# A change to a kernel

A Trainium2 kernel in raw Bass. Each change is traced through the code before it is run; then its result is given, and at the end why.

## The inputs

From the reference program:

~~~python
kernel_name = 'mk_prb_d1_jaxref_r4_4ffff2'
~~~

The reference program's inputs, by name, type and shape:

~~~text
L0_attn_x: float32 [16, 512, 256]
L0_attn_log_lambda: float32 [64]
L0_attn_B_w: float32 [64, 256]
L0_attn_C_w: float32 [256, 64]
L0_attn_D_skip: float32 [256]
L0_attn_ssm_norm_w: float32 [256]
L0_attn_ffn_norm_w: float32 [256]
L0_attn_w1: float32 [688, 256]
L0_attn_w2: float32 [256, 688]
L0_attn_w3: float32 [688, 256]
L0_ffn_gate_w: float32 [32, 256]
L0_ffn_gate_bias: float32 [32]
L0_ffn_w_gate: float32 [32, 128, 256]
L0_ffn_w_up: float32 [32, 128, 256]
L0_ffn_w_down: float32 [32, 256, 128]
L0_ffn_sh_gate: float32 [256, 256]
L0_ffn_sh_up: float32 [256, 256]
L0_ffn_sh_down: float32 [256, 256]
~~~

## The kernel

This version passes the check below. Parts that the changes do not touch are left out, as marked.

~~~python
from contextlib import ExitStack
import concourse.bass as bass
from concourse import mybir
P = 128
F32 = mybir.dt.float32
BF16 = mybir.dt.bfloat16
U32 = mybir.dt.uint32
ALU = mybir.AluOpType
ACT = mybir.ActivationFunctionType
AX_X = mybir.AxisListType.X
ds = bass.ds
D = 256
DC = D // P
N_STATE = 64
D_FF = 688
FT = -(-D_FF // P)
E = 32
NG = 8
EG = E // NG
TOP_GROUPS = 4
K = 8
INNER = 128
SHARED = 256
# ... lines 24 to 27 left out
ROW = D + E
GT = 4
G = GT * P
class Steps:
    def __init__(self, eng, sem):
        self.eng, self.sem, self.n = eng, sem, 0
    def done(self, ins):
        ins.then_inc(self.sem, 1)
        self.n += 1
    def wait(self):
        self.eng.wait_ge(self.sem, self.n)
def build(nc, x, log_lambda, BT, CT, D_skip, ssm_w, ssm_w_col, ffn_w_col, w13T, w2T, gateT, gate_bias, wexp,
          shguT, shdT, out):
    T = x.shape[0]
    NT = T // P
    GROUPS = T // G
    HALVES = 2
    HT = NT // HALVES
    HW = HT * E
    HALF_ROWS = HT * K * P
    NTILE = NT * K + E
    ALL = NTILE // 2
    NSLOT = NTILE * P
    SAME = -(-(HALF_ROWS - E * (2 * P - 1)) // (2 * P))
    OWN = -(-(HALF_ROWS - E * (P - 1)) // P)
    FIRST_HALF = HT * K + E
    LATE_SAME = -(-(HALF_ROWS - E * P - E * (2 * P - 1)) // (2 * P))
    LATE_PAIRS_AT = NTILE - 2 * LATE_SAME
    TE_C = -(-NTILE // P)
    RING = 4
    CH = FT + SHARED // P
    FULL = (FT - 1) * P
    REST = D_FF - FULL
# ... lines 61 to 66 stand in the diff
    assert GROUPS == 16 and NT == 64 and CH == 8 and ALL % 2 == 0 and FIRST_HALF % 2 == 0
    sorted_rows = nc.dram_tensor("sorted_rows", [NSLOT, ROW], F32).ap()
# ... lines 69 to 74 left out
    with ExitStack() as ctx:
        def sb(name, shape, dt=F32):
            return ctx.enter_context(nc.sbuf_tensor(name, shape, dt))
        def sem(name):
            return ctx.enter_context(nc.semaphore(name))
# ... lines 80 to 82 left out
        AT_X = 11264
        AT_ROWS = AT_X + 4 * GT * D
        assert AT_ROWS + HT * ROW == E * WEXP
        xr = [big[:, AT_X + j * GT * D:AT_X + (j + 1) * GT * D].rearrange("p (t d) -> p t d", d=D) for j in range(4)]
        xe = sb("xe", [P, HT * ROW])
        rows_of = [big[:, AT_ROWS:].rearrange("p (t w) -> p t w", w=ROW), xe[:, :].rearrange("p (t w) -> p t w", w=ROW)]
# ... lines 89 to 97 left out
        w13 = sb("w13", [P, 2, DC, FULL])
        w13_last = sb("w13_last", [P, DC, UP_AT + REST])
        w2 = sb("w2", [P, FT, D])
        shgu = sb("shgu", [P, 2, DC, SHARED])
        shd = sb("shd", [P, SHARED // P, D])
        bT = sb("bT", [P, DC, N_STATE])
        cT = sb("cT", [2 * N_STATE, D])
        gT = sb("gT", [P, DC, E])
        skip_w = sb("skip_w", [P, D])
        ssmw_col = sb("ssmw_col", [P, DC])
        ffnw_col = sb("ffnw_col", [P, DC])
        bias_row = sb("bias_row", [P, E])
        loglam = sb("loglam", [2 * N_STATE, 1])
        lam = sb("lam", [2 * N_STATE, 1])
        lam_b = sb("lam_b", [2 * N_STATE, GH])
# ... lines 113 to 121 stand in the diff
        te_row = sb("te_row", [1, 2 * NTILE], U32)
        te_u = sb("te_u", [P, 2, TE_C], U32)
# ... lines 124 to 131 left out
        at = [0]
        def scratch(n):
            at[0] += n
            assert at[0] <= AT_X
# ... lines 136 to 144 stand in the diff
        ne, base, ones_e, full_f, full, expert_i = (scratch(E) for _ in range(6))
        (two_f, two, odd, apart, cut, apart_part, cut_part, endt, end_odd, held, shared_at, left, tiles_f, single,
# ... lines 147 to 152 left out
        den = scratch(HT)
        te_cmp = scratch(TE_C * E).rearrange("p (c e) -> p c e", e=E)
        te_f = scratch(TE_C)
        tile_f = scratch(TE_C)
        tile_u = scratch(TE_C).bitcast(U32)
# ... lines 158 to 164 stand in the diff
        def scores_of(h):
            return te(scores)[:, h * HT:(h + 1) * HT, :]
        ARENA = 9472
        arena = sb("arena", [P, ARENA])
        at[0] = 0
# ... lines 170 to 176 left out
        x1 = take(GT * D).rearrange("p (t d) -> p t d", d=D)
# ... lines 178 to 189 stand in the diff
        at[0] = 0
# ... lines 191 to 194 left out
        at[0] = at_zT
# ... lines 196 to 199 left out
        part_late = [big[:, (1 + j) * GT * D:(2 + j) * GT * D].rearrange("p (t d) -> p t d", d=D) for j in range(3)]
# ... lines 201 to 206 stand in the diff
        pool_step = sem("pool_step")
# ... lines 208 to 212 left out
        a0_xn_dve = sem("a0_xn_dve")
        a0_xn_act = sem("a0_xn_act")
        a0_xposed = sem("a0_xposed")
        a0_xT_ready = sem("a0_xT_ready")
        a0_products_ready = sem("a0_products_ready")
        a0_lT_ready = sem("a0_lT_ready")
        a0_logits_ready = sem("a0_logits_ready")
        logits_kept = sem("logits_kept")
        ms_x_ready = sem("ms_x_ready")
# ... lines 222 to 234 stand in the diff
        xn_ready = sem("xn_ready")
# ... lines 236 to 241 left out
        rinv_stored = sems("rinv_stored", HALVES)
# ... lines 243 to 246 left out
        x1_ready = sem("x1_ready")
# ... lines 248 to 254 left out
        h_made = sem("h_made")
# ... lines 256 to 279 left out
        part_loaded = sems("part_loaded", RING)
# ... lines 281 to 287 stand in the diff
        def state_rows(half):
            return slice(half * N_STATE, (half + 1) * N_STATE)
# ... lines 290 to 314 left out
        def results_stored(eng, pairs):
            for q in range(RING):
                eng.wait_ge(ey_stored[q], 16 * len(range(q, pairs, RING)))
# ... lines 318 to 333 stand in the diff
                             (ssmw_row, ssm_w.partition_broadcast(P)),
# ... lines 335 to 342 stand in the diff
                             (w2[:, 0:FT - 1, :], w2T[0:FULL, :].rearrange("(f p) d -> p f d", p=P)),
# ... lines 344 to 350 stand in the diff
                    sp.dma_start(rinv_b[state_rows(half), g % 2, :],
                                 rinv_rows[g * GT + 2 * half:g * GT + 2 * half + 2, :].rearrange("t p -> (t p)")
                                 .partition_broadcast(N_STATE)).then_inc(rinv_loaded[g % 2], 16)
# ... lines 354 to 363 stand in the diff
                sp.wait_ge(te_stored, 16)
# ... lines 365 to 367 left out
            def load_wexp(lo, hi):
                sp.dma_start(big[:, lo:hi], wexp[:, lo:hi]).then_inc(wexp_loaded, 16)
# ... lines 370 to 372 left out
            for g in range(FIRST - 1):
# ... lines 374 to 377 left out
                if g + 2 == FIRST:
# ... lines 379 to 388 stand in the diff
            def load_rows(n):
                sp.dma_start(rows[n % RING], pair_rows(sorted_rows, n)).then_inc(rows_loaded[n % RING], 16)
# ... lines 391 to 397 left out
            def load_wexp_over_rows(j):
                sp.wait_ge(scattered[0][j], 16 * K * PIECE)
                load_wexp(AT_ROWS + j * PIECE * ROW, AT_ROWS + (j + 1) * PIECE * ROW)
            sp.wait_ge(x_used, FIRST)
            sp.wait_ge(xposed, FIRST)
            for j in range(PIECES - 1):
                load_wexp_over_rows(j)
            sp.wait_ge(xT_ready, FIRST + 1)
            sp.dma_start(kept_xT, xT.rearrange("p c n -> p (c n)")).then_inc(xT_stored, 16)
            sp.wait_ge(x_used, FIRST + 1)
# ... lines 408 to 451 left out
            sp.dma_start(part_of(FIRST), group_rows(parts, FIRST)).then_inc(part_reloaded, 16)
# ... lines 453 to 466 left out
        @block.gpsimd
# ... lines 468 to 495 stand in the diff
                            out_offset=bass.IndirectOffsetOnAxis(ap=slots[:, half * HT + t, k:k + 1], axis=0),
                            in_=rows_of[half][:, t, :], in_offset=None).then_inc(scattered[half][t // PIECE], 16)
# ... lines 498 to 510 left out
        def _(act):
            step = Steps(act, act_step)
            act.dma_start(gT[:, :, :], gateT).then_inc(router_loaded, 16)
            act.wait_ge(consts_made, 1)
            def a0_std(g):
                act.wait_ge(var_ready, g + 1)
                nc.scalar.activation(rstd[:, g * GT:(g + 1) * GT], mv[:, g * GT:(g + 1) * GT, 1], ACT.Sqrt,
# ... lines 518 to 524 stand in the diff
                last.then_inc(a0_xn_act, 1)
            def xn_a0(g):
                return rows_of[g // 8][:, g % 8 * GT:(g % 8 + 1) * GT, 0:D]
# ... lines 528 to 538 stand in the diff
                nc.scalar.activation(rinv[:, of_half], rinv[:, of_half], ACT.Sqrt, bias=rms_eps[:, :]
                                     ).then_inc(rms_x_ready, 1)
            def a0_keep_rinv(half):
                act.wait_ge(a0_logits_ready, 8 * (half + 1))
                nc.scalar.activation(rinvT[:, half, :], ps[0:HT, 7, 2 * P:3 * P], ACT.Copy).then_inc(rinvT_ready, 1)
# ... lines 544 to 546 left out
            def a0_keep_logits(g):
# ... lines 548 to 569 stand in the diff
                    last = nc.scalar.activation(xT[:, c, :], ps[:, c, :], ACT.Copy)
                last.then_inc(xT_ready, 1)
            def rms_z(n):
                act.wait_ge(x1_ready, n + 1)
                for t in range(GT):
                    last = nc.scalar.activation(z[:, t, :], x1[:, t, :], ACT.Square, accum_out=ssz[:, t:t + 1])
                step.done(last)
                step.wait()
                nc.scalar.activation(ssz[:, :], ssz[:, :], ACT.Sqrt, bias=rms_eps[:, :], scale=1.0 / D
                                     ).then_inc(rms_z_ready, 1)
# ... lines 580 to 584 left out
            def gate_tile(g, s):
                c = CH * g + s
                act.wait_ge(gu_ready, c + 1)
                if c >= 2:
                    act.wait_ge(h_made, c - 1)
# ... lines 590 to 592 left out
            def act_group(g, more):
                for s in range(CH):
# ... lines 595 to 597 left out
                    if more and s == 5:
# ... lines 599 to 611 stand in the diff
                act_group(g, True)
            def rT_copy(n):
                act.wait_ge(rposed, n + 1)
                nc.scalar.activation(rT[n % 2], ps[:, n % 2, :], ACT.Copy).then_inc(rT_ready, 1)
# ... lines 616 to 643 left out
        def _(dve):
            step = Steps(dve, dve_step)
            tt, tsc = nc.vector.tensor_tensor, nc.vector.tensor_scalar
            def do(ins):
                step.done(ins)
                step.wait()
            def a0_stats(g):
                dve.wait_ge(x_loaded[g % 4], 16 * (g // 4 + 1))
                for t in range(GT):
                    last = nc.vector.bn_stats(bn6[:, g % 2, t, :], xr[g % 4][:, t, :])
                do(last)
                for t in range(GT):
                    last = nc.vector.bn_aggr(mv[:, g * GT + t, :], bn6[:, g % 2, t, :])
                do(last)
                dve.sem_inc(var_ready, 1)
            def normalise(dst, src, g, tiles):
                for t in range(tiles):
                    i = g * GT + t
                    last = tsc(dst[:, t, :], src[:, t, :], rstd[:, i:i + 1], nmr[:, i:i + 1], ALU.mult, ALU.add)
                return last
            def a0_normalise(g):
                of_g = slice(g * GT, (g + 1) * GT)
                dve.wait_ge(std_ready, g + 1)
                do(nc.vector.reciprocal(rstd[:, of_g], rstd[:, of_g]))
# ... lines 668 to 675 stand in the diff
                tt(rinv[:, of_half], rinv[:, of_half], rstd[:, of_half], ALU.mult).then_inc(ms_x_ready, 1)
            def a0_inverse(half):
                of_half = slice(half * HT, (half + 1) * HT)
# ... lines 679 to 696 stand in the diff
                tt(hi01, v[0], v[1], ALU.max)
# ... lines 698 to 717 left out
            def r_top8(b):
# ... lines 719 to 721 left out
                for j in range(8):
# ... lines 723 to 743 stand in the diff
                    do(nc.vector.tensor_copy(full_u, ne))
                else:
# ... lines 746 to 752 stand in the diff
                    nc.vector.tensor_copy(single, tiles_u)
# ... lines 754 to 762 left out
            def bases_first():
# ... lines 764 to 781 stand in the diff
                tt(single, single, two, ALU.subtract)
# ... lines 783 to 789 stand in the diff
                do(tt(base, base, held, ALU.add))
# ... lines 791 to 796 left out
            def r_slot_table(half):
# ... lines 798 to 802 left out
                do(tt(wt, wt, table, ALU.add))
# ... lines 804 to 823 stand in the diff
                          ends.unsqueeze(1).to_broadcast([P, TE_C, E]), ALU.is_ge))
# ... lines 825 to 847 left out
                dve.sem_inc(te_ready, 1)
            def r_choice(half, k):
# ... lines 850 to 858 left out
                    r_mask()
# ... lines 860 to 884 stand in the diff
                    normalise(xn_late, x_of(g), g, GT).then_inc(xn_ready, 1)
            def bu_scale(n):
                dve.wait_ge(rinv_loaded[n % 2], 32 * (n // 2 + 1))
                dve.wait_ge(bu_ready, n + 1)
                tt(bu, ps[:, 0, 0:GH], rinv_b[:, n % 2, :], ALU.mult).then_inc(bu_scaled, 1)
            def scan(n):
                dve.wait_ge(bu_scaled, n + 1)
                do(nc.vector.tensor_tensor_scan(hs[state_rows(0), :], lam_b[state_rows(0), :], bu[state_rows(0), :], 0.0,
                                                ALU.mult, ALU.add))
                nc.vector.tensor_copy(carried[state_rows(1), :], hs[state_rows(0), GH - 1:GH]).then_inc(carry_ready, 1)
                dve.wait_ge(carry_ready, n + 1)
                nc.vector.tensor_tensor_scan(hs[state_rows(1), :], lam_b[state_rows(1), :], bu[state_rows(1), :],
                                             carried[state_rows(1), :], ALU.mult, ALU.add).then_inc(hs_ready, 1)
            def make_x1(n):
# ... lines 899 to 965 left out
            def finish_tiles():
                tiles = range((GROUPS - 1) * GT, NT)
                for i in tiles:
                    combine(i)
                dve.wait_ge(down_done, CH * GROUPS)
                for t, i in enumerate(tiles):
                    tt(gathered_at[place(i)][:, 0, :], gathered_at[place(i)][:, 0, :],
                       ps[:, 6 + t // 2, t % 2 * D:(t % 2 + 1) * D], ALU.add).then_inc(summed, 1)
            def dve_group(g, more):
                if more:
                    a1_norm(g + 1)
                for s in range(CH):
# ... lines 978 to 986 left out
                    if more and s == 4:
# ... lines 988 to 1017 stand in the diff
            experts = [[dve.alloc_register(f"dve_expert{j}_{k}") for k in range(4)] for j in range(3)]
# ... lines 1019 to 1075 left out
                dve_group(g, g + 1 < GROUPS)
        @block.tensor
# ... lines 1078 to 1120 stand in the diff
                        last = tp(ps[:, c, t * P:(t + 1) * P], src[:, t, c * P:(c + 1) * P], ident[:, :])
                last.then_inc(posed, 1)
            def transpose_x(n):
                if n > FIRST:
                    pe.wait_ge(xn_ready, n - FIRST)
                transpose_group(xn_of(n), xposed)
            def transpose_z(n):
                pe.wait_ge(z_ready, n + 1)
                transpose_group(z, zposed)
            def bu_product(n):
                pe.wait_ge(xT_ready, n + 1)
                for c in range(DC):
                    for half in range(2):
                        last = mm(ps[state_rows(half), 0, 0:GH], bT[:, c, :], xT[:, c, half_cols(half)],
                                  start=c == 0, stop=c == DC - 1)
                last.then_inc(bu_ready, 1)
            def y_product(n):
                pe.wait_ge(hs_ready, n + 1)
                for t in (0, 2, 1, 3):
                    at_n = state_rows(t // 2)
                    last = mm(ps[:, t // 2, (t % 2) * D:(t % 2 + 1) * D], hs[at_n, t % 2 * P:(t % 2 + 1) * P], cT[at_n, :],
                              start=True, stop=True)
                last.then_inc(y_ready, 1)
            def gu_product(g, s):
                c0 = CH * g + s
                if c0 >= 2:
                    pe.wait_ge(h_made, c0 - 1)
# ... lines 1148 to 1151 left out
                else:
                    src = xT if s < 2 else zT
                    w = shgu if s < 2 else w13
                    lo = P * (s if s < 2 else s - 2)
# ... lines 1156 to 1160 left out
            def down_product(g, s):
                c = CH * g + s
                pe.wait_ge(h_made, c + 1)
# ... lines 1164 to 1182 stand in the diff
                            pe.wait_ge(zT_reloaded, 16)
                    gu_product(g, s)
# ... lines 1185 to 1187 left out
                    if more and s == 2:
# ... lines 1189 to 1213 stand in the diff
            def load_offsets(n):
# ... lines 1215 to 1299 left out
~~~

## The check

Each version is built for the chip and then run in the instruction-level simulator with its race detector on. The run must end, and the outputs must be finite and agree with the reference within bounds. A version can fail by a data race, a semaphore race, a deadlock, NaN or inf, wrong values, a read of memory that it has not written, or a refusal by the build. The simulator fills memory that was never written with NaN and refuses most reads of bytes that still belong to an earlier tile. The race detector takes semaphore waits and drains, with what follows from them, as order. Queue order serves between TensorE's matmuls and transposes, except in the row-tile case below; on another engine it does not order a compute instruction's write after an earlier compute instruction's read, whatever the distance. It also counts as data races, when nothing orders them, two engines on one PSUM bank and 32-partition quadrant, reads included; two matmuls from different row tiles of one tiling mode into one bank and quadrant; and two Pool instructions in which different Q7 cores both read or both write the same 16 partitions, the cores being counted from each operand's start partition. A wait on an engine's compute instruction covers its earlier compute instructions. Most reads of SBUF or PSUM bytes last written under another tensor's name are refused, padding included.

## Change 1, to the kernel above

~~~diff
--- before.py
+++ after.py
@@ -61,6 +61,8 @@
     UP_AT = 64
     GH = G // 2
     FIRST = HT // GT
+    PICKED = float(2 ** 17 + 1)
+    GONE = -9e29
     LATE = range(FIRST, GROUPS)
     PIECES = 8
     PIECE = HT // PIECES
@@ -113,9 +115,8 @@
         rinv_b = sb("rinv_b", [2 * N_STATE, 2, GH])
         carried = sb("carried", [2 * N_STATE, 1])
         ident = sb("ident", [P, P])
-        before = sb("before", [P, P], BF16)
+        after = sb("after", [P, P], BF16)
         ones_bf = sb("ones_bf", [P, P], BF16)
-        zeros_bf = sb("zeros_bf", [P, P], BF16)
         ln_eps = sb("ln_eps", [P, 1])
         rms_eps = sb("rms_eps", [P, 1])
         slots = sb("slots", [P, NT, K], U32)
@@ -136,9 +137,9 @@
             return big[:, at[0] - n:at[0]]
         logits = scratch(NT * E)
         scores = scratch(NT * E)
-        sc, work, sel, table, wt = (scratch(HW) for _ in range(5))
+        sc, work, picked, table, wt = (scratch(HW) for _ in range(5))
         masked, slot_t, repl = table, table, work
-        sel_et = scratch(HW // 2).bitcast(BF16)
+        sel = scratch(HW // 2).bitcast(BF16)
         restart_et = scratch(256).bitcast(BF16)
         max8 = scratch(2 * 8 * K).rearrange("p (b t k) -> p b t k", b=2, k=K)
         top_slots = scratch(HT * K)
@@ -158,7 +159,7 @@
         pad_row = scratch(ROW)
         ssmw_row = wt[:, 0:D]
         hi01, lo01, hi23, lo23 = (work[:, k * HT * NG:(k + 1) * HT * NG] for k in range(4))
-        gs, rank, beats = (sel[:, k * HT * NG:(k + 1) * HT * NG] for k in range(3))
+        gs, rank, beats = (picked[:, k * HT * NG:(k + 1) * HT * NG] for k in range(3))
         gs_tg, rank_tg, beats_tg = (a.rearrange("p (t g) -> p t g", g=NG) for a in (gs, rank, beats))
         def te(a):
             return a.rearrange("p (t e) -> p t e", e=E)
@@ -178,12 +179,13 @@
         z = take(GT * D).rearrange("p (t d) -> p t d", d=D)
         at_zT = at[0]
         zT = take(DC * G).rearrange("p (c n) -> p c n", c=DC)
+        at_h = at[0]
         HR = 3
         h = [take(G) for _ in range(HR)]
         gate = [take(G) for _ in range(2)]
         part_early = [take(GT * D).rearrange("p (t d) -> p t d", d=D) for _ in range(2)]
         assert at[0] == ARENA
-        at[0] = at_zT
+        at[0] = at_h
         a0_xT = [take(DC * G).rearrange("p (c n) -> p c n", c=DC) for _ in range(2)]
         a0_lT = [take(P) for _ in range(2)]
         rinvT = take(2 * P)[0:HT, :].rearrange("p (h n) -> p h n", n=P)
@@ -201,6 +203,7 @@
         ps = ctx.enter_context(nc.psum_tensor("ps", [P, 8, 512], F32))
         x_loaded = sems("x_loaded", 4)
         router_loaded = sem("router_loaded")
+        small_loaded = sem("small_loaded")
         consts_loaded = sem("consts_loaded")
         consts_made = sem("consts_made")
         routing_consts_made = sem("routing_consts_made")
@@ -222,13 +225,15 @@
         scores_ready = sem("scores_ready")
         rms_x_ready = sem("rms_x_ready")
         bT_folded = sem("bT_folded")
+        skip_folded = sem("skip_folded")
+        lam_spread = sem("lam_spread")
         w13_folded = sem("w13_folded")
         lam_ready = sem("lam_ready")
-        sel_et_ready = sem("sel_et_ready")
+        sel_ready = sem("sel_ready")
         ranks_ready = sem("ranks_ready")
         ranks_used = sem("ranks_used")
         padded = sems("padded", 2)
-        routing_done = sem("routing_done")
+        slots_ready = sem("slots_ready")
         te_ready = sem("te_ready")
         te_stored = sem("te_stored")
         te_loaded = sem("te_loaded")
@@ -281,7 +286,11 @@
         summed = sem("summed")
         out_stored = sems("out_stored", DEEP)
         block = ctx.enter_context(nc.Block())
-        CONSTS = 19
+        SMALL = 10
+        CONSTS = 9
+        SLOT_PIECES = 4
+        SLOT_PIECE = HT // SLOT_PIECES
+        assert FIRST == 8
         WEXP_LOADS = 1 + 1 + PIECES
         def hidden_rows(s):
             return slice(0, P) if s < CH - 1 else slice(UP_AT, UP_AT + REST)
@@ -318,16 +327,20 @@
         def scattered_all(eng, half):
             for j in range(PIECES):
                 eng.wait_ge(scattered[half][j], 16 * K * PIECE)
+        def store_pads(eng, half):
+            lo, hi = ((OWN - 1, FIRST_HALF), (FIRST_HALF, LATE_PAIRS_AT))[half]
+            eng.dma_start(sorted_rows[lo * P:hi * P, :].rearrange("(t p) w -> p t w", p=P),
+                          pad_row.unsqueeze(1).to_broadcast([P, hi - lo, ROW])).then_inc(padded[half], 16)
         @block.sync
         def _(sp):
             def load_x(n, g):
                 sp.dma_start(xr[n % 4], group_rows(x, g)).then_inc(x_loaded[n % 4], 16)
             def load_x_a0(n):
                 if n >= 4:
-                    sp.wait_ge(a0_xn_dve, n - 3)
+                    sp.wait_ge(a0_xn_dve, min(n - 3, FIRST))
                     sp.wait_ge(a0_xn_act, n - 3)
                 load_x(n, n % GROUPS)
-            for n in range(GROUPS):
+            for n in range(6):
                 load_x_a0(n)
             for dst, src in ((bT[:, :, :], BT), (ssmw_col[:, :], ssm_w_col),
                              (skip_w[:, :], D_skip.partition_broadcast(P)),
@@ -335,8 +348,11 @@
                              (loglam[state_rows(0), :], log_lambda.rearrange("(n a) -> n a", a=1)),
                              (loglam[state_rows(1), :], log_lambda.rearrange("(n a) -> n a", a=1)),
                              (bias_row[:, :], gate_bias.partition_broadcast(P)),
-                             (cT[state_rows(0), :], CT), (cT[state_rows(1), :], CT), (ffnw_col[:, :], ffn_w_col),
-                             (shgu[:, :, :, :], shguT), (w13[:, 0, :, :], w13T[:, 0, :, 0:FULL]),
+                             (cT[state_rows(0), :], CT), (cT[state_rows(1), :], CT), (ffnw_col[:, :], ffn_w_col)):
+                sp.dma_start(dst, src).then_inc(small_loaded, 16)
+            for n in range(6, 11):
+                load_x_a0(n)
+            for dst, src in ((shgu[:, :, :, :], shguT), (w13[:, 0, :, :], w13T[:, 0, :, 0:FULL]),
                              (w13[:, 1, :, :], w13T[:, 1, :, 0:FULL]),
                              (w13_last[:, :, 0:REST], w13T[:, 0, :, FULL:]),
                              (w13_last[:, :, UP_AT:], w13T[:, 1, :, FULL:]),
@@ -344,7 +360,7 @@
                              (w2[rest_rows(0), FT - 1, :], w2T[FULL:, :]), (w2[rest_rows(1), FT - 1, :], w2T[FULL:, :]),
                              (shd[:, :, :], shdT)):
                 sp.dma_start(dst, src).then_inc(consts_loaded, 16)
-            for n in range(GROUPS, GROUPS + 4):
+            for n in range(11, 14):
                 load_x_a0(n)
             def load_rinv(g):
                 for half in range(2):
@@ -354,10 +370,10 @@
             sp.wait_ge(rinv_stored[0], 16)
             for g in range(2):
                 load_rinv(g)
+            for n in range(14, GROUPS + 4):
+                load_x_a0(n)
             sp.wait_ge(routing_consts_made, 1)
-            for k, (lo, hi) in enumerate(((OWN - 1, FIRST_HALF), (FIRST_HALF, LATE_PAIRS_AT))):
-                sp.dma_start(sorted_rows[lo * P:hi * P, :].rearrange("(t p) w -> p t w", p=P),
-                             pad_row.unsqueeze(1).to_broadcast([P, hi - lo, ROW])).then_inc(padded[k], 16)
+            store_pads(sp, 1)
             def turn_tile_experts():
                 sp.wait_ge(te_ready, 1)
                 sp.dma_start(te_dram.rearrange("k (p c) -> p k c", c=TE_C), te_u[:, :, :]).then_inc(te_stored, 16)
@@ -379,10 +395,9 @@
                     sp.wait_ge(rinv_stored[1], 16)
                 sp.wait_ge(bu_scaled, g + 1)
                 load_rinv(g + 2)
-                if g == 4:
+                if g == 5:
                     turn_tile_experts()
-                if g == 5:
-                    sp.wait_ge(routing_done, 2)
+                    sp.wait_ge(slots_ready, HALVES * SLOT_PIECES)
                     for k in range(2):
                         sp.wait_ge(padded[k], 16)
                     load_wexp(0, AT_X)
@@ -468,28 +483,45 @@
         def _(pool):
             step = Steps(pool, pool_step)
             step.done(nc.gpsimd.memset(ident[:, :], 0.0))
-            step.done(nc.gpsimd.memset(before[:, :], 1.0))
+            step.done(nc.gpsimd.memset(after[:, :], -1.0))
             nc.gpsimd.memset(ones_bf[:, :], 1.0)
-            nc.gpsimd.memset(zeros_bf[:, :], 0.0)
             nc.gpsimd.memset(w13_last[:, :, REST:UP_AT], 0.0)
             nc.gpsimd.memset(ln_eps[:, :], LN_EPS)
             nc.gpsimd.memset(rms_eps[:, :], RMS_EPS)
             step.wait()
             nc.gpsimd.affine_select(out=ident[:, :], in_=ident[:, :], compare_op=ALU.not_equal, fill=1.0, base=0,
                                     pattern=[[-1, P]], channel_multiplier=1)
-            nc.gpsimd.affine_select(out=before[:, :], in_=before[:, :], compare_op=ALU.is_gt, fill=0.0, base=0,
-                                    pattern=[[1, P]], channel_multiplier=-1).then_inc(consts_made, 1)
+            step.done(nc.gpsimd.affine_select(out=after[:, :], in_=after[:, :], compare_op=ALU.is_gt, fill=0.0, base=0,
+                                              pattern=[[-1, P]], channel_multiplier=1))
+            step.wait()
+            nc.gpsimd.affine_select(out=after[:, :], in_=after[:, :], compare_op=ALU.not_equal, fill=PICKED - 1, base=0,
+                                    pattern=[[-1, P]], channel_multiplier=1).then_inc(consts_made, 1)
             nc.gpsimd.memset(pad_row, 0.0)
+            step.done(nc.gpsimd.memset(lam_b[:, :], 1.0))
             step.done(nc.gpsimd.memset(restart_et, 1.0))
             nc.gpsimd.iota(tile_u, pattern=[[1, TE_C]], base=0, channel_multiplier=TE_C)
             nc.gpsimd.iota(expert_u, pattern=[[1, E]], base=0, channel_multiplier=0)
             step.wait()
             nc.gpsimd.memset(restart_et.rearrange("p (e t) -> p e t", t=HT)[:, :, 0:1], 0.0
                              ).then_inc(routing_consts_made, 1)
+            pool.wait_ge(small_loaded, 16 * SMALL)
+            for c in range(DC):
+                last = nc.gpsimd.tensor_scalar(bT[:, c, :], bT[:, c, :], ssmw_col[:, c:c + 1], None, ALU.mult)
+            last.then_inc(bT_folded, 1)
+            nc.gpsimd.tensor_tensor(skip_w[:, :], skip_w[:, :], ssmw_row, ALU.mult).then_inc(skip_folded, 1)
+            pool.wait_ge(lam_ready, 1)
+            nc.gpsimd.tensor_scalar(lam_b[:, :], lam_b[:, :], lam[:, :], None, ALU.mult).then_inc(lam_spread, 1)
+            pool.wait_ge(consts_loaded, 16 * CONSTS)
+            for c in range(DC):
+                for m in range(2):
+                    nc.gpsimd.tensor_scalar(w13[:, m, c, :], w13[:, m, c, :], ffnw_col[:, c:c + 1], None, ALU.mult)
+                last = nc.gpsimd.tensor_scalar(w13_last[:, c, :], w13_last[:, c, :], ffnw_col[:, c:c + 1], None, ALU.mult)
+            last.then_inc(w13_folded, 1)
             for half in range(HALVES):
                 pool.wait_ge(padded[half], 16)
-                pool.wait_ge(routing_done, half + 1)
                 for t in range(HT):
+                    if t % SLOT_PIECE == 0:
+                        pool.wait_ge(slots_ready, half * SLOT_PIECES + t // SLOT_PIECE + 1)
                     for k in range(K):
                         pool.indirect_dma_start(
                             out=sorted_rows[0:(FIRST_HALF if half == 0 else NTILE) * P, :],
@@ -518,7 +550,7 @@
                                      bias=ln_eps[:, :]).then_inc(std_ready, 1)
             def a0_normalise(g):
                 act.wait_ge(nmr_ready, g + 1)
-                for t in range(GT // 2, GT):
+                for t in range(GT // 2 if g < FIRST else 0, GT):
                     i = g * GT + t
                     last = nc.scalar.activation(xn_a0(g)[:, t, :], xr[g % 4][:, t, :],
                                                 ACT.Identity, bias=nmr[:, i:i + 1], scale=rstd[:, i:i + 1])
@@ -528,11 +560,11 @@
             def a0_copy(g):
                 act.wait_ge(a0_xposed, g + 1)
                 for c in range(DC):
-                    last = nc.scalar.activation(a0_xT[g % 2][:, c, :], ps[:, 2 * (g % 2) + c, :], ACT.Copy)
+                    last = nc.scalar.activation(a0_xT[g % 2][:, c, :], ps[:, 2 + 2 * (g % 2) + c, :], ACT.Copy)
                 last.then_inc(a0_xT_ready, 1)
             def a0_copy_products(g):
                 act.wait_ge(a0_products_ready, g + 1)
-                nc.scalar.activation(a0_lT[g % 2], ps[:, 4 + g % 2, 0:P], ACT.Copy).then_inc(a0_lT_ready, 1)
+                nc.scalar.activation(a0_lT[g % 2], ps[:, 6, 0:P], ACT.Copy).then_inc(a0_lT_ready, 1)
             def a0_rms(half):
                 of_half = slice(half * HT, (half + 1) * HT)
                 act.wait_ge(ms_x_ready, half + 1)
@@ -548,22 +580,8 @@
                 if g % 8 == 7:
                     a0_keep_rinv(g // 8)
                 act.wait_ge(a0_logits_ready, g + 1)
-                nc.scalar.activation(logits[:, g * GT * E:(g + 1) * GT * E], ps[:, 6 + g % 2, 0:GT * E], ACT.Copy
+                nc.scalar.activation(logits[:, g * GT * E:(g + 1) * GT * E], ps[:, 7, 0:P], ACT.Copy
                                      ).then_inc(logits_kept, 1)
-            for g in range(-3, GROUPS):
-                if 0 <= g + 2 < GROUPS:
-                    a0_normalise(g + 2)
-                if 0 <= g + 1 < GROUPS:
-                    a0_copy(g + 1)
-                if 0 <= g + 3 < GROUPS:
-                    a0_std(g + 3)
-                if g >= 0:
-                    a0_copy_products(g)
-                if g >= 1:
-                    a0_keep_logits(g - 1)
-                if (g + 2) % 8 == 7 and g > 0:
-                    a0_rms((g + 2) // 8)
-            a0_keep_logits(GROUPS - 1)
             def xT_copy(n):
                 act.wait_ge(xposed, n + 1)
                 for c in range(DC):
@@ -599,13 +617,37 @@
                         rms_z(g + 1)
                 if more:
                     zT_copy(g + 1)
-            xT_copy(0)
-            act.wait_ge(consts_loaded, 16 * CONSTS)
-            nc.scalar.activation(lam[:, :], loglam[:, :], ACT.Sigmoid).then_inc(lam_ready, 1)
-            act.wait_ge(logits_kept, GROUPS)
-            nc.scalar.activation(scores, logits, ACT.Sigmoid).then_inc(scores_ready, 1)
-            rms_z(0)
+            def make_scores(half):
+                of_half = slice(half * HW, (half + 1) * HW)
+                act.wait_ge(logits_kept, (half + 1) * FIRST)
+                nc.scalar.activation(scores[:, of_half], logits[:, of_half], ACT.Sigmoid).then_inc(scores_ready, 1)
+            for g in range(-3, GROUPS):
+                if 0 <= g + 2 < GROUPS:
+                    a0_normalise(g + 2)
+                if 0 <= g + 1 < GROUPS:
+                    a0_copy(g + 1)
+                if 0 <= g + 3 < GROUPS:
+                    a0_std(g + 3)
+                if g >= 0:
+                    a0_copy_products(g)
+                if g >= 1:
+                    a0_keep_logits(g - 1)
+                if (g + 2) % 8 == 7 and g > 0:
+                    a0_rms((g + 2) // 8)
+                if g == 4:
+                    act.wait_ge(routing_consts_made, 1)
+                    store_pads(act, 0)
+                if g == FIRST:
+                    make_scores(0)
+                    act.wait_ge(small_loaded, 16 * SMALL)
+                    nc.scalar.activation(lam[:, :], loglam[:, :], ACT.Sigmoid).then_inc(lam_ready, 1)
+                if g == 10:
+                    xT_copy(0)
+                if g == 14:
+                    rms_z(0)
+            a0_keep_logits(GROUPS - 1)
             zT_copy(0)
+            make_scores(1)
             for half in range(HALVES):
                 act.wait_ge(rinv_stored[half], 16)
             for g in range(FIRST):
@@ -668,8 +710,9 @@
                 do(nc.vector.scalar_tensor_tensor(nmr[:, of_g], mv[:, of_g, 0], -1.0, rstd[:, of_g],
                                                   ALU.mult, ALU.mult))
                 dve.sem_inc(nmr_ready, 1)
-                normalise(rows_of[g // 8][:, g % 8 * GT:(g % 8 + 1) * GT, 0:D], xr[g % 4], g, GT // 2
-                          ).then_inc(a0_xn_dve, 1)
+                if g < FIRST:
+                    normalise(rows_of[g // 8][:, g % 8 * GT:(g % 8 + 1) * GT, 0:D], xr[g % 4], g, GT // 2
+                              ).then_inc(a0_xn_dve, 1)
             def a0_mean_square(half):
                 of_half = slice(half * HT, (half + 1) * HT)
                 do(tt(rinv[:, of_half], mv[:, of_half, 1], rstd[:, of_half], ALU.mult))
@@ -679,18 +722,9 @@
                 dve.wait_ge(rms_x_ready, half + 1)
                 do(nc.vector.reciprocal(rinv[:, of_half], rinv[:, of_half]))
                 dve.sem_inc(rinv_ready, 1)
-            for g in range(-4, GROUPS - 2):
-                if g + 2 >= 0:
-                    a0_normalise(g + 2)
-                if g + 4 < GROUPS:
-                    a0_stats(g + 4)
-                if g + 2 in (7, 15):
-                    a0_mean_square((g + 2) // 8)
-                if g + 2 == 8:
-                    a0_inverse(0)
-            a0_inverse(1)
             def r_pairs(half):
-                dve.wait_ge(scores_ready, 1)
+                dve.wait_ge(scores_ready, half + 1)
+                dve.wait_ge(small_loaded, 16 * SMALL)
                 dve.wait_ge(routing_consts_made, 1)
                 do(tt(te(sc), scores_of(half), bias_row[:, :].unsqueeze(1).to_broadcast([P, HT, E]), ALU.add))
                 v = [sc.rearrange("p (n j) -> p n j", j=EG)[:, :, j] for j in range(EG)]
@@ -723,21 +757,20 @@
                     t = 8 * b + j
                     last = nc.vector.match_replace(te(repl)[:, t, :], max8[:, b % 2, j, :], te(masked)[:, t, :], -1e30)
                 step.done(last)
-            def r_select():
+            def r_select(half):
                 step.wait()
-                tt(sel_et.rearrange("p (e t) -> p t e", t=HT), te(repl), te(masked), ALU.not_equal
-                   ).then_inc(sel_et_ready, 1)
-                do(tt(sel, repl, masked, ALU.not_equal))
+                tsc(sel, repl, GONE, None, ALU.is_lt).then_inc(sel_ready, 1)
+                do(nc.vector.scalar_tensor_tensor(picked, repl, GONE, scores[:, half * HW:(half + 1) * HW],
+                                                  ALU.is_lt, ALU.mult))
             def r_slots(half, b):
                 r = slice(512 * b, 512 * (b + 1))
-                counts, ranks = ps[:, 2 + 2 * b, :], ps[:, 3 + 2 * b, :]
+                at_bank = 4 + 2 * b if half == 0 else 0
+                counts, ranks = ps[:, at_bank, :], ps[:, at_bank + 1, :]
                 dve.wait_ge(ranks_ready, 2 * half + b + 1)
                 do(nc.vector.tensor_tensor_scan(work[:, r], restart_et, counts, 0.0, ALU.mult, ALU.add))
                 do(nc.vector.tensor_copy(ne[:, b * 512 // HT:(b + 1) * 512 // HT],
                                          work[:, r].rearrange("p (e t) -> p e t", t=HT)[:, :, HT - 1]))
-                do(tt(work[:, r], work[:, r], counts, ALU.subtract))
-                step.done(tt(work[:, r], work[:, r], ranks, ALU.add))
-                step.wait()
+                do(tt(work[:, r], work[:, r], ranks, ALU.add))
                 dve.sem_inc(ranks_used, 1)
             def r_bases(half):
                 if half == 0:
@@ -746,7 +779,7 @@
                     do(tt(left, held, ne, ALU.add))
                     do(tsc(left, left, -float(P), 0.0, ALU.add, ALU.max))
                     nc.vector.tensor_copy(full_u, left)
-                    do(tsc(cut, held, -1.0, float(P), ALU.mult, ALU.add))
+                    do(tsc(cut, held, -1.0, P + PICKED, ALU.mult, ALU.add))
                     do(tsc(left, left, float(P - 1), None, ALU.add))
                     do(nc.vector.tensor_copy(tiles_u, left))
                     do(tsc(tiles_u, tiles_u, P.bit_length() - 1, None, ALU.logical_shift_right))
@@ -764,18 +797,18 @@
                 nc.vector.memset(ones_e, 1.0)
                 nc.vector.tensor_copy(shared_at, expert_u)
                 tt(odd, full, two, ALU.subtract)
-                do(tsc(cut_part, full, float(P), None, ALU.mult))
+                do(tsc(cut_part, full, float(P), PICKED, ALU.mult, ALU.add))
                 do(nc.vector.tensor_tensor_scan(endt, ones_e, two, 0.0, ALU.mult, ALU.add))
                 do(nc.vector.tensor_tensor_scan(end_odd, ones_e, odd, 0.0, ALU.mult, ALU.add))
-                tt(held, ne, cut_part, ALU.subtract)
+                nc.vector.scalar_tensor_tensor(held, ne, PICKED, cut_part, ALU.add, ALU.subtract)
                 tt(base, endt, two, ALU.subtract)
-                tsc(cut, two, float(P), None, ALU.mult)
+                tsc(cut, two, float(P), PICKED, ALU.mult, ALU.add)
                 do(tsc(end_odd, end_odd, first_odd, None, ALU.add))
                 do(tsc(shared_at, shared_at, first_shared, None, ALU.add))
                 do(tt(apart, end_odd, odd, ALU.subtract))
                 do(tt(apart, apart, endt, ALU.subtract))
                 do(tt(apart_part, shared_at, end_odd, ALU.subtract))
-                tsc(base, base, float(P), 1.0, ALU.mult, ALU.add)
+                tsc(base, base, float(P), None, ALU.mult)
                 tsc(apart_part, apart_part, float(P), None, ALU.mult)
                 do(tsc(apart, apart, float(P), None, ALU.mult))
             def bases_second():
@@ -783,7 +816,7 @@
                 do(nc.vector.tensor_tensor_scan(sum_two, ones_e, two, 0.0, ALU.mult, ALU.add))
                 do(nc.vector.tensor_tensor_scan(end_single, ones_e, single, 0.0, ALU.mult, ALU.add))
                 tsc(cut_part, two, float(P), None, ALU.mult)
-                tsc(base, shared_at, float(P), 1.0, ALU.mult, ALU.add)
+                tsc(base, shared_at, float(P), None, ALU.mult)
                 do(tsc(end_late, sum_two, late_tiles, float(NTILE), ALU.subtract, ALU.add))
                 do(tsc(end_single, end_single, last_shared, 1.0, ALU.add, ALU.add))
                 tt(cut_part, cut_part, cut, ALU.add)
@@ -804,20 +837,20 @@
                 do(tt(work, work, wt, ALU.add))
                 do(tt(te(slot_t).rearrange("p t e -> p e t"), work.rearrange("p (e t) -> p e t", t=HT),
                       base.unsqueeze(2).to_broadcast([P, E, HT]), ALU.add))
-                do(tt(slot_t, slot_t, sel, ALU.mult))
-                for t in range(HT):
+            def r_top_slots(half, j):
+                tiles = range(j * SLOT_PIECE, (j + 1) * SLOT_PIECE)
+                for t in tiles:
                     last = nc.vector.max(top_slots[:, t * K:(t + 1) * K], te(slot_t)[:, t, :])
                 do(last)
-                step.done(tsc(slots[:, half * HT:(half + 1) * HT, :].rearrange("p t k -> p (t k)"), top_slots, -1.0,
-                              None, ALU.add))
+                of_piece = slice(j * SLOT_PIECE * K, (j + 1) * SLOT_PIECE * K)
+                tsc(slots[:, half * HT:(half + 1) * HT, :].rearrange("p t k -> p (t k)")[:, of_piece],
+                    top_slots[:, of_piece], -PICKED, None, ALU.add).then_inc(slots_ready, 1)
             def r_weights(half):
-                do(tt(te(wt), scores_of(half), te(sel), ALU.mult))
-                do(nc.vector.tensor_reduce(den, te(wt), AX_X, ALU.add))
+                do(nc.vector.tensor_reduce(den, te(picked), AX_X, ALU.add))
                 do(tsc(den, den, 1e-20, None, ALU.add))
                 do(nc.vector.reciprocal(den, den))
                 do(tsc(den, den, ROUTE_SCALE, None, ALU.mult))
-                do(tt(rows_of[half][:, :, D:ROW], te(wt), den.unsqueeze(2).to_broadcast([P, HT, E]), ALU.mult))
-                dve.sem_inc(routing_done, 1)
+                do(tt(rows_of[half][:, :, D:ROW], te(picked), den.unsqueeze(2).to_broadcast([P, HT, E]), ALU.mult))
             def r_tile_experts():
                 def count_ended(out, ends):
                     do(tt(te_cmp, tile_f.unsqueeze(2).to_broadcast([P, TE_C, E]),
@@ -860,25 +893,31 @@
                 elif k < 7:
                     r_top8(k - 3)
                 else:
-                    r_select()
+                    r_select(half)
             def route(g, s):
-                if g == 0:
-                    r_choice(0, s)
-                for half, after in ((0, 1), (1, 4)):
-                    if g == after and s == 0:
-                        r_slot_table(half)
-                        r_weights(half)
-                    if half == 1 and g == after and s == 1:
-                        r_tile_experts()
+                if g == 0 and s == 0:
+                    r_slot_table(0)
+                    r_top_slots(0, 0)
+                elif g == 0 and s == 1:
+                    for j in range(1, SLOT_PIECES):
+                        r_top_slots(0, j)
                 k = (CH * g + s - 12) // 2
                 if 0 <= k < 8 and s % 2 == 0:
                     r_choice(1, k)
-            def route_late(g):
-                if g in (0, 3):
-                    half = g // 3
-                    r_slots(half, 0)
-                    r_slots(half, 1)
-                    r_bases(half)
+                if g == 3 and s == 3:
+                    r_weights(1)
+                if g == 5 and s == 0:
+                    r_slot_table(1)
+                elif g == 5 and s == 1:
+                    for j in range(SLOT_PIECES):
+                        r_top_slots(1, j)
+                elif g == 5 and s == 2:
+                    r_tile_experts()
+            def route_late(g, s):
+                if g in (3, 4) and s == 6:
+                    r_slots(1, g - 3)
+                if g == 4 and s == 7:
+                    r_bases(1)
             def a1_norm(g):
                 if g > FIRST:
                     dve.wait_ge(x_loaded[g % 4], 16 * ((GROUPS + g) // 4 + 1))
@@ -988,30 +1027,41 @@
                         make_x1(g + 1)
                     if more and s == 6:
                         make_z(g + 1)
+                    if g < FIRST:
+                        route_late(g, s)
                 if g < GROUPS - 1:
                     finish_part(g)
                 else:
                     finish_tiles()
-                if g < FIRST:
-                    route_late(g)
-            dve.wait_ge(consts_loaded, 16 * CONSTS)
-            dve.wait_ge(consts_made, 1)
-            for c in range(DC):
-                last = tsc(bT[:, c, :], bT[:, c, :], ssmw_col[:, c:c + 1], None, ALU.mult)
-            last.then_inc(bT_folded, 1)
-            do(nc.vector.memset(lam_b[:, :], 1.0))
-            do(tt(skip_w[:, :], skip_w[:, :], ssmw_row, ALU.mult))
-            bu_scale(0)
-            dve.wait_ge(lam_ready, 1)
-            do(tsc(lam_b[:, :], lam_b[:, :], lam[:, :], None, ALU.mult))
-            scan(0)
-            for c in range(DC):
-                for m in range(2):
-                    tsc(w13[:, m, c, :], w13[:, m, c, :], ffnw_col[:, c:c + 1], None, ALU.mult)
-                last = tsc(w13_last[:, c, :], w13_last[:, c, :], ffnw_col[:, c:c + 1], None, ALU.mult)
-            last.then_inc(w13_folded, 1)
-            make_x1(0)
+            for g in range(-4, GROUPS - 2):
+                if g + 2 >= 0:
+                    a0_normalise(g + 2)
+                if g + 4 < GROUPS:
+                    a0_stats(g + 4)
+                if g + 2 in (7, 15):
+                    a0_mean_square((g + 2) // 8)
+                if g + 2 == 8:
+                    a0_inverse(0)
+                if g in (8, 9, 10, 11):
+                    r_choice(0, g - 8)
+                if g == 11:
+                    bu_scale(0)
+                    dve.wait_ge(lam_spread, 1)
+                    scan(0)
+                if g == 12:
+                    r_choice(0, 4)
+                    r_choice(0, 5)
+                if g == 13:
+                    r_choice(0, 6)
+                    dve.wait_ge(skip_folded, 1)
+                    make_x1(0)
+            a0_inverse(1)
+            r_choice(0, 7)
             make_z(0)
+            r_weights(0)
+            for b in range(2):
+                r_slots(0, b)
+            r_bases(0)
             for g in range(FIRST):
                 dve_group(g, True)
             offsets = [[dve.alloc_register(f"dve_offset{j}_{k}") for k in range(4)] for j in range(3)]
@@ -1078,43 +1128,34 @@
         def _(pe):
             mm, tp = nc.tensor.matmul, nc.tensor.transpose
             def a0_transpose(g):
-                pe.wait_ge(a0_xn_dve, g + 1)
+                pe.wait_ge(a0_xn_dve, min(g + 1, FIRST))
                 pe.wait_ge(a0_xn_act, g + 1)
                 src = rows_of[g // 8][:, g % 8 * GT:(g % 8 + 1) * GT, 0:D]
                 for c in range(DC):
                     for t in range(GT):
-                        last = tp(ps[:, 2 * (g % 2) + c, t * P:(t + 1) * P], src[:, t, c * P:(c + 1) * P], ident[:, :])
+                        last = tp(ps[:, 2 + 2 * (g % 2) + c, t * P:(t + 1) * P], src[:, t, c * P:(c + 1) * P], ident[:, :])
                 last.then_inc(a0_xposed, 1)
             def a0_router(g):
                 pe.wait_ge(a0_xT_ready, g + 1)
                 for c in range(DC):
                     for t in range(GT):
-                        last = mm(ps[t * E:(t + 1) * E, 4 + g % 2, 0:P], gT[:, c, :], a0_xT[g % 2][:, c, t * P:(t + 1) * P],
+                        last = mm(ps[t * E:(t + 1) * E, 6, 0:P], gT[:, c, :], a0_xT[g % 2][:, c, t * P:(t + 1) * P],
                                   start=c == 0, stop=c == DC - 1, tile_position=(0, t * E))
                 last.then_inc(a0_products_ready, 1)
             def a0_logits(g):
                 pe.wait_ge(a0_lT_ready, g + 1)
-                if g >= 2:
-                    pe.wait_ge(logits_kept, g - 1)
-                last = tp(ps[:, 6 + g % 2, 0:P], a0_lT[g % 2], ident[:, :])
+                if g >= 1:
+                    pe.wait_ge(logits_kept, g)
+                last = tp(ps[:, 7, 0:P], a0_lT[g % 2], ident[:, :])
                 if g % 8 == 7:
                     pe.wait_ge(rinv_ready, g // 8 + 1)
                     last = tp(ps[0:HT, 7, 2 * P:3 * P], rinv[:, g // 8 * HT:(g // 8 + 1) * HT], ident[:, :])
                 last.then_inc(a0_logits_ready, 1)
-            pe.wait_ge(consts_made, 1)
-            pe.wait_ge(router_loaded, 16)
-            a0_transpose(0)
-            for g in range(GROUPS):
-                if g + 1 < GROUPS:
-                    a0_transpose(g + 1)
-                a0_router(g)
-                if g >= 1:
-                    a0_logits(g - 1)
-            a0_logits(GROUPS - 1)
             def rank_product(half, b):
-                cols = sel_et[:, 512 * b:512 * (b + 1)]
-                mm(ps[:, 2 + 2 * b, :], ones_bf[:, :], cols, start=True, stop=True)
-                mm(ps[:, 3 + 2 * b, :], before[:, :], cols, start=True, stop=True).then_inc(ranks_ready, 1)
+                cols = sel.rearrange("p (t e) -> p e t", e=E)[:, b * E // 2:(b + 1) * E // 2, :]
+                at_bank = 4 + 2 * b if half == 0 else 0
+                mm(ps[:, at_bank, :], ones_bf[:, :], cols, start=True, stop=True)
+                mm(ps[:, at_bank + 1, :], after[:, :], cols, start=True, stop=True).then_inc(ranks_ready, 1)
             def transpose_group(src, posed):
                 for c in range(DC):
                     for t in range(GT):
@@ -1164,19 +1205,18 @@
                 if s == 0:
                     if g > 0:
                         pe.wait_ge(part_ready, g)
-                    for b in range(2):
-                        mm(ps[:, 6 + b, :], zeros_bf[:, :],
-                           ident[:, :].bitcast(BF16).unsqueeze(1).to_broadcast([P, 2, 2 * P]), start=True, stop=False)
+                    else:
+                        pe.wait_ge(ranks_used, 2)
                 for t in (0, 2, 1, 3):
                     at_p = slice(0, P) if s < CH - 1 else rest_rows(t // 2)
                     w = shd[:, s, :] if s < 2 else w2[at_p, s - 2, :]
                     last = mm(ps[:, 6 + t // 2, (t % 2) * D:(t % 2 + 1) * D], h[c % HR][at_p, t * P:(t + 1) * P], w,
-                              start=False, stop=s == CH - 1 and t % 2 == 1)
+                              start=s == 0 and t % 2 == 0, stop=s == CH - 1 and t % 2 == 1, skip_group_check=True)
                 last.then_inc(down_done, 1)
             def pe_group(g, more):
                 for s in range(CH):
-                    if g in (1, 4) and s < 2:
-                        pe.wait_ge(ranks_used, 2 * (g // 4) + s + 1)
+                    if g == 0 and s == 1:
+                        pe.wait_ge(ranks_used, 1)
                     if s == 2:
                         pe.wait_ge(zT_ready, g + 1)
                         if g == FIRST:
@@ -1189,25 +1229,42 @@
                         bu_product(g + 1)
                     if more and s == 4:
                         y_product(g + 1)
+                    if g in (3, 4) and s == 6:
+                        pe.wait_ge(sel_ready, 2)
+                        pe.wait_ge(x1_ready, g + 2)
+                        rank_product(1, g - 3)
                     if s >= 1:
                         down_product(g, s - 1)
                 if more:
+                    if g in (3, 4):
+                        pe.wait_ge(ranks_used, g)
                     transpose_z(g + 1)
                 down_product(g, CH - 1)
-                if g in (0, 3):
-                    pe.wait_ge(sel_et_ready, g // 3 + 1)
-                    pe.wait_ge(h_made, CH * (g + 1))
-                    rank_product(g // 3, 0)
-                    rank_product(g // 3, 1)
-            pe.wait_ge(a0_xT_ready, GROUPS)
-            transpose_x(0)
-            pe.wait_ge(bT_folded, 1)
+            pe.wait_ge(consts_made, 1)
+            pe.wait_ge(router_loaded, 16)
+            a0_transpose(0)
+            for g in range(GROUPS):
+                if g + 1 < GROUPS:
+                    a0_transpose(g + 1)
+                if g >= 1:
+                    a0_logits(g - 1)
+                a0_router(g)
+                if g == 9:
+                    transpose_x(0)
+                if g == 11:
+                    pe.wait_ge(bT_folded, 1)
+                    bu_product(0)
+                if g == 13:
+                    pe.wait_ge(small_loaded, 16 * SMALL)
+                    y_product(0)
+            a0_logits(GROUPS - 1)
+            pe.wait_ge(sel_ready, 1)
+            pe.wait_ge(logits_kept, GROUPS)
+            rank_product(0, 0)
+            rank_product(0, 1)
+            transpose_z(0)
             pe.wait_ge(consts_loaded, 16 * CONSTS)
-            bu_product(0)
-            y_product(0)
             pe.wait_ge(w13_folded, 1)
-            transpose_z(0)
-            pe.wait_ge(logits_kept, GROUPS)
             for g in range(FIRST):
                 pe_group(g, True)
             regs = [[pe.alloc_register(f"offset{j}_{k}") for k in range(4)] for j in range(3)]
~~~

### Trace

1. Hunks in order.
- Constants PICKED = 131073 and GONE = -9e29. Tensor `before` becomes `after`; `zeros_bf` goes.
- Scratch `sel` becomes `picked`, `sel_et` becomes `sel`. The A0 tiles in the arena start at `at_h`.
- New semaphores `small_loaded`, `skip_folded`, `lam_spread`, `slots_ready`; SMALL 10, CONSTS 9, four slot pieces.
- SP: loads reordered, `store_pads` split between SP and ACT, `turn_tile_experts` moved to g == 5.
- Pool: builds `after` and takes the weight folds.
- ACT: A0 banks moved, group 0's front work put inside the A0 loop, scores made by half.
- DVE: normalises only g < 8, routing pieces moved, new slot arithmetic.
- PE: A0 on banks 2-7, ranks on 4-7 or 0-1, no zeroing matmul in `down_product`.

2. DMA counts. The first list has bT, ssmw_col, skip_w, ssmw_row, two loglam, bias_row, two cT and ffnw_col: 10. The second has shgu, two w13, two w13_last, w2, two w2 rests and shd: 9. Both constants match.

3. x loads. `a0_xn_dve` now stops at 8; SP waits `min(n - 3, FIRST)` and PE `min(g + 1, FIRST)`. Does load 12 overwrite xr[0] while DVE still reads x 8? `a0_xn_act >= 9` means ACT normalised group 8 after `nmr_ready` 9, which follows DVE's stats. Ordered. Load 16 waits for 13, so group 12 is done.

4. SP against the others. Load 14 stands behind `rinv_stored[0]`. DVE needs x 14 at its g = 10. `a0_keep_rinv(0)` runs in ACT iteration 8 and needs `a0_logits(7)`, whose `rinv_ready` 1 comes from DVE g = 6, with `a0_rms(0)` in ACT iteration 5. No cycle.

5. A0 PSUM. Transposes of g use banks 2,3 or 4,5. The rewrite for g+1 follows `a0_router(g-1)`, which waited `a0_xT_ready >= g`, so ACT has read them. Bank 6 is now single: `a0_logits(g-1)` precedes `a0_router(g)` and waits `a0_lT_ready >= g`, so the last product has been read. Bank 7: `pe.wait_ge(logits_kept, g)`; `a0_keep_rinv` precedes the keep on ACT. ACT's copy of products g waits only for router g, behind logits g-1, which need lT g-1 and keep g-2, both from ACT iteration g-1. No cycle.

6. Group 0 inside A0. PE g=9 transposes into banks 0,1; ACT g=10 copies; PE g=11 waits `bT_folded` and makes bu in bank 0 after `xT_ready`. DVE g=11 issues `a0_normalise(13)` and stats 15 before blocking on `bu_ready`, so ACT and PE advance. `lam_spread` needs `lam_ready` from ACT g=8. PE g=13 waits `hs_ready`; DVE g=13 does its normalise 15 and mean square before `make_x1(0)`. ACT g=14 runs `rms_z(0)`. Every wait points to earlier work. The x for `make_x1(0)` is load 16, issued by then.

7. Arena. From `at_h` there are 3*512 + 2*512 + 2*1024 = 4608 columns; the A0 tiles printed take 2048 + 256 + 256 = 2560. Lines 191-194 are left out, with 2048 spare. h and gate share these bytes: the first gate write follows `gu_ready`, so all A0 matmuls are past, and ACT waits for both `rinv_stored` before group 0. x1, z, xT and zT no longer overlap A0, which step 6 requires.

8. Pool. The second `affine_select` on `after` follows a `step.wait()`. lam_b's memset is covered by a later wait before it is scaled. The w13_last gap memset is covered too, and its DMAs touch columns 0:48 and 64:112. All operands are SBUF and start at partition 0. ssmw_row lies in wt; DVE's printed wt writes, in `r_slot_table`, come after its `skip_folded` wait.

9. Slot arithmetic. `after[k, m]` is -1 for k > m, 131072 at k = m, 0 below; all exact in bf16. Work = inclusive tile count minus later tokens, plus 131072 on a selection. For a selected token: earlier tiles + earlier rows + 1 + 131072 = rank + PICKED. An unselected one stays at most about 4096. `ne` is copied before ranks are added. Cuts: `full*P + PICKED`, `two*P + PICKED`, and for half 1 `P + PICKED - held`, to which `two*P` without PICKED is added: PICKED once each. `held = (ne + PICKED) - cut_part` cancels it. Base lost its 1, and slots subtract PICKED. An unselected value is below about 4096 + 69632 = 73728, under 131073, so `max` picks the eight chosen. Sums stay below 2^24. Lines 791-802 are left out.

10. Selection. Does `is_lt GONE` also catch masked groups? It does only if their fill is below -9e29; `r_mask` lies in omitted lines. `match_replace` writes -1e30, below GONE. `picked` equals the old selected scores.

11. Ranks for half 0: banks 4-7 after `logits_kept` 16, so ACT has left them. `gu_product(0, 1)` waits `ranks_used` 1 and `down_product(0, 0)` waits 2. The old gates fit gu on 2,3 and 4,5; tile 0 uses banks ACT left before `logits_kept` 16.

12. Ranks for half 1, g = 3 and 4, s = 6, banks 0,1. PE waits `x1_ready >= g+2`, so y has been read. DVE at s = 6 waits `ranks_ready` 3 then 4; PE at s = 6 needs only h of s = 4 and x1. `transpose_z` then waits `ranks_used` 3 or 4. No cycle and no bank overlap. `sel` is rewritten at g=3 s=2, long after `ranks_ready` 2 was seen by DVE.

13. `down_product`. t order 0,2,1,3: t=0 starts bank 6, t=2 bank 7. The Trainium skill's PSUM page says the first matmul clears the bits of the whole 2 KiB bank over its quadrants, so t=1 and t=3 overwrite and later s accumulate. Previous sums are read by `part_ready`. Output covers 128 partitions, so every quadrant is cleared.

14. Slots and scatter. `slots_ready` gets 4 + 4 increments, all DVE. Pool waits half*4 + piece + 1; `r_weights` of the half precedes these, so row weights are covered. top_slots is rewritten for half 1 after many DVE self-waits that cover the earlier reads. SP overwrites the scratch only after `te_ready`, 8 slots and both pads. SP g=5 issues `load_rinv(7)` before it waits for `te_ready`, which DVE raises at g=5 s=2 without needing that load.

15. Weighing. The riskiest new access is the reuse of banks 0,1 by half 1's ranks; `pe.wait_ge(ranks_used, g)` and the x1 wait close it. The remaining doubt is the mask fill and omitted base lines. No printed line yields a fault, so a pass is expected.

Verdict before the run: it passes the check (chance of passing: 79 in 100).

### Result

The version passed the check. It also gave the right result on a Trainium2 chip.

## Why change 1 passed

A near version failed with a data race:

~~~text
PsumBankConflict: PSUM bank conflict (core 0): PE WRITE(ps) and the earlier Activation READ(ps) both use PSUM bank 6, partitions 0-31, and nothing orders them: the earlier instruction is Activation instruction #16 and engine PE is only synchronized with Activation instructions through #14.
Prior Instruction I-5316 : ACT Activation wait:S[a0_products_ready]>=1 out=[dt.float32@arena_set+6912:[[9472, 128], [1, 128]]] in=[dt.float32@ps_set+3072:[[4096, 128], [1, 128]], 0, 1, 0] func=ActivationFunctionType.Copy  update:S[a0_lT_ready]++1
[cut]
~~~

From that version to this one:

~~~diff
--- before.py
+++ after.py
@@ -565,5 +565,5 @@
             def a0_copy_products(g):
                 act.wait_ge(a0_products_ready, g + 1)
-                nc.scalar.activation(a0_lT[g % 2], ps[:, 6, g % 2 * P:(g % 2 + 1) * P], ACT.Copy).then_inc(a0_lT_ready, 1)
+                nc.scalar.activation(a0_lT[g % 2], ps[:, 6, 0:P], ACT.Copy).then_inc(a0_lT_ready, 1)
             def a0_rms(half):
                 of_half = slice(half * HT, (half + 1) * HT)
@@ -581,5 +581,5 @@
                     a0_keep_rinv(g // 8)
                 act.wait_ge(a0_logits_ready, g + 1)
-                nc.scalar.activation(logits[:, g * GT * E:(g + 1) * GT * E], ps[:, 7, g % 2 * P:(g % 2 + 1) * P], ACT.Copy
+                nc.scalar.activation(logits[:, g * GT * E:(g + 1) * GT * E], ps[:, 7, 0:P], ACT.Copy
                                      ).then_inc(logits_kept, 1)
             def xT_copy(n):
@@ -1140,12 +1140,12 @@
                 for c in range(DC):
                     for t in range(GT):
-                        last = mm(ps[t * E:(t + 1) * E, 6, g % 2 * P:(g % 2 + 1) * P], gT[:, c, :], a0_xT[g % 2][:, c, t * P:(t + 1) * P],
+                        last = mm(ps[t * E:(t + 1) * E, 6, 0:P], gT[:, c, :], a0_xT[g % 2][:, c, t * P:(t + 1) * P],
                                   start=c == 0, stop=c == DC - 1, tile_position=(0, t * E))
                 last.then_inc(a0_products_ready, 1)
             def a0_logits(g):
                 pe.wait_ge(a0_lT_ready, g + 1)
-                if g >= 2:
-                    pe.wait_ge(logits_kept, g - 1)
-                last = tp(ps[:, 7, g % 2 * P:(g % 2 + 1) * P], a0_lT[g % 2], ident[:, :])
+                if g >= 1:
+                    pe.wait_ge(logits_kept, g)
+                last = tp(ps[:, 7, 0:P], a0_lT[g % 2], ident[:, :])
                 if g % 8 == 7:
                     pe.wait_ge(rinv_ready, g // 8 + 1)
@@ -1247,7 +1247,7 @@
                 if g + 1 < GROUPS:
                     a0_transpose(g + 1)
-                a0_router(g)
                 if g >= 1:
                     a0_logits(g - 1)
+                a0_router(g)
                 if g == 9:
                     transpose_x(0)
~~~

The tightest place is the A0 router, where each group's products go to `ps[:, 6, 0:P]`. ACT copies one group out while PE goes on to the next.

The protection is program order. PE issues `a0_logits(g - 1)` before `a0_router(g)`, and `a0_logits(g - 1)` waits `a0_lT_ready >= g`. That is the increment on ACT's bank 6 copy of group g-1.

In the near version `a0_router(g)` came first. For g = 1 it waits only `a0_xT_ready >= 2`, from `a0_copy(1)`. ACT then issues one `a0_std(3)` instruction and the `a0_copy_products(0)` read. That fits the message: PE synchronized through #14, the read is #16. The read's offset 3072 is bank 6, column 0, and 6912 is `a0_lT[0]`. The writer is likely `a0_router(1)`.

Its `g % 2 * P` columns gave no protection. The check counts bank and 32-partition quadrant, and the Trainium skill's PSUM page says disjoint columns of one bank still collide.

Bank 7 had the same pattern: waiting `logits_kept` at g - 1 left ACT's read of the previous group open (not run). `pe.wait_ge(logits_kept, g)` now closes it.

The trace in hindsight. The forecast was right. Step 5 decided it: it names both protections, logits before router with `a0_lT_ready >= g` for bank 6 and `logits_kept` g for bank 7, and finds no cycle. Recounted, no step's conclusion is false; step 12's "needs only" leaves out `pe.wait_ge(sel_ready, 2)`, which DVE meets earlier, at g = 3, s = 2.

Step 15 called the reuse of banks 0,1 the riskiest access; the near run points to bank 6 instead.

Step 7's 4608 columns, and the 2048 of `a0_xT` within its 2560, agree with the message: 9472 - 4608 + 2048 = 6912. Steps 9 and 10 left open lines 791-802 and `r_mask`, and step 6 took `make_x1` unseen; the pass settles those for the tested inputs.

To carry over. When two PSUM buffers are folded into one bank, check that the next TensorE write waits for the engine that reads the previous contents, even if the columns differ; here the issue order of `a0_logits(g - 1)` and `a0_router(g)` carries that wait.
